# Starting credits for the loop-carried semaphores of the two adjacency sweeps, with their wait thresholds shifted to match

A Trainium2 kernel in raw Bass, reviewed for correctness before it was run.

## The reference

~~~python
import numpy as np
import jax
import jax.numpy as jnp
def _softmax(x, axis=-1):
    return jax.nn.softmax(x, axis=axis)
def _gelu(x):
    return jax.nn.gelu(x, approximate=True)
def _silu(x):
    return jax.nn.silu(x)
def _sigmoid(x):
    return jax.nn.sigmoid(x)
def _layernorm(x, axis=-1, eps=1e-5):
    m = jnp.mean(x, axis=axis, keepdims=True)
    v = jnp.var(x, axis=axis, keepdims=True)
    return (x - m) / jnp.sqrt(v + eps)
def _scatter_add(tgt, idx, src, axis=0):
    return tgt.at[idx].add(src)
def _segment_sum(src, seg, n):
    return jax.ops.segment_sum(src, seg, n)
kernel_name = 'mk_adj_preln_d1_adj_128_6d1711'
def setup_inputs(seed: int = 0):
    np.random.seed(seed)
    _w = jnp.asarray
    def _rec_inputs():
        import jax
        import jax.numpy as jnp
        _gk = jax.random.key(seed)
        x = -9.806e-05 + 1 * jax.random.normal(jax.random.fold_in(_gk, 1), (8192, 128), jnp.float32)
        _w = (1.0 + jnp.arange(8192, dtype=jnp.float32)) ** -0.5
        _w = _w / _w.mean()
        _pij = jnp.clip(0.000488281 * _w[:, None] * _w[None, :], 0.0, 1.0)
        _a = jax.random.uniform(jax.random.fold_in(_gk, 2), (8192, 8192)) < _pij
        _a = jnp.logical_or(_a, jnp.eye(8192, dtype=bool))
        _af = _a.astype(jnp.float32)
        _af = _af * jax.random.uniform(jax.random.fold_in(_gk, 3), (8192, 8192), jnp.float32, 0.05, 1)
        adj = _af
        return x, adj
    x, adj = _rec_inputs()
    def _L0_gnn_setup():
        import jax, jax.numpy as jnp
        import numpy as np
        def _lap_mul(A, x):
            d = 1.0 / jnp.sqrt(jnp.sum(A, axis=-1))
            return d[:, None] * (A @ (d[:, None] * x))
        key = jax.random.key(seed)
        k1, k2, k3, k4, k5, k6 = jax.random.split(key, 6)
        N, D_IN, D_OUT = (4096, 128, 128)
        x = jax.random.normal(k1, (N, D_IN), dtype=jnp.float32)
        A = jax.random.uniform(k2, (N, N), dtype=jnp.float32)
        s1 = 1.0 / np.sqrt(D_IN)
        W1 = jax.random.uniform(k3, (D_IN, D_OUT), minval=-s1, maxval=s1, dtype=jnp.float32)
        b1 = jax.random.uniform(k4, (D_OUT,), minval=-s1, maxval=s1, dtype=jnp.float32)
        W2 = jax.random.uniform(k5, (D_IN, D_OUT), minval=-s1, maxval=s1, dtype=jnp.float32)
        b2 = jax.random.uniform(k6, (D_OUT,), minval=-s1, maxval=s1, dtype=jnp.float32)
        return {'x': x, 'A': A, 'W1': W1, 'b1': b1, 'W2': W2, 'b2': b2, 'sigma': 1, 'k': 4}
    _L0_gnn_all = _L0_gnn_setup()
    _L0_gnn_in = {k: v for k, v in _L0_gnn_all.items() if k in ('W1', 'b1', 'W2', 'b2', )}
    del _L0_gnn_all
    return {
        "x": x,
        "adj": adj,
        "L0_gnn_W1": _L0_gnn_in["W1"],
        "L0_gnn_b1": _L0_gnn_in["b1"],
        "L0_gnn_W2": _L0_gnn_in["W2"],
        "L0_gnn_b2": _L0_gnn_in["b2"],
    }
def reference(x, adj, L0_gnn_W1, L0_gnn_b1, L0_gnn_W2, L0_gnn_b2):
    import jax
    import jax.numpy as jnp
    def _L0_gnn_ref(x, A, W1, b1, W2, b2, sigma, k):
        import jax, jax.numpy as jnp
        import numpy as np
        def _lap_mul(A, x):
            d = 1.0 / jnp.sqrt(jnp.sum(A, axis=-1))
            return d[:, None] * (A @ (d[:, None] * x))
        z = _lap_mul(A, x) @ W1 + b1
        z = jax.nn.leaky_relu(z, negative_slope=0.1)
        sq = jnp.sum(z * z, axis=-1)
        d2 = sq[:, None] + sq[None, :] - 2.0 * (z @ z.T)
        d2 = jnp.maximum(d2, 0.0)
        S = jnp.sqrt(d2 + 1e-10)
        S = jnp.exp(-S / (2.0 * sigma))
        order = jnp.argsort(-S, axis=-1)
        ranks = jnp.argsort(order, axis=-1)
        S = jnp.where(ranks < k, S, 0.0)
        A2 = S + A
        out = _lap_mul(A2, x) @ W2 + b2
        return out
    h = jnp.maximum(_layernorm(x, axis=-1), 0.0)
    x = x + _L0_gnn_ref(h, adj, L0_gnn_W1, L0_gnn_b1, L0_gnn_W2, L0_gnn_b2, 1, 4)
    return x
_drawn_inputs = setup_inputs
def setup_inputs(seed=0):
    import zlib
    import numpy as np
    out = dict(_drawn_inputs(seed))
    spreads = {}
    factors = {}
    for name, (base, spread) in spreads.items():
        noise = np.random.default_rng([zlib.crc32(name.encode()), seed]).standard_normal(out[name].shape)
        drawn = base * np.exp(spread * noise) if base else spread * noise
        out[name] = jnp.asarray(drawn.astype(out[name].dtype))
    for name, factor in factors.items():
        out[name] = (out[name] * factor).astype(out[name].dtype)
    return out
~~~

## The kernel before

This version passed the check below.

~~~python
from contextlib import ExitStack
import concourse.bass as bass
import concourse.mybir as mybir
import numpy as np
P = 128
N = 8192
D = 128
TILES = N // P
SLAB = 512
SLABS = N // SLAB
QT = SLAB // P
QUADS = TILES // QT
GROUPS = 4
SPG = SLABS // GROUPS
QPG = QUADS // GROUPS
RING = 4
BLOCK = QT * SLAB
TOPK = 4
PADT = 2
QUARTER = 2048
QUARTERS = N // QUARTER
EPS_LN = 1e-5
EPS_DIST = 1e-10
SLOPE = 0.1
def build(nc, x, at_blocks, w1, b1, w2, b2, out, w_table):
    f32, bf16, u32 = mybir.dt.float32, mybir.dt.bfloat16, mybir.dt.uint32
    ALU = mybir.AluOpType
    ACT = mybir.ActivationFunctionType
    AX = mybir.AxisListType
    ds = bass.ds
    x_tiles = x.rearrange("(t p) d -> p t d", p=P)
    out_tiles = out.rearrange("(t p) d -> p t d", p=P)
    w_tiles = w_table.rearrange("(t p) d -> p t d", p=P)
    def first_mult(g):
        return QUADS - QPG * g
    def mults_before(g):
        return sum(SPG * QPG * i for i in range(g))
    def sweep2_len(g):
        return QUADS - QPG * g
    def sweep2_before(g):
        return sum(SPG * sweep2_len(i) for i in range(g))
    MULTS1 = mults_before(GROUPS)
    READS1 = SLABS * QUADS
    READS2 = READS1 + sweep2_before(GROUPS)
    MULTS2 = MULTS1 + sweep2_before(GROUPS)
    ADDS = QUADS - 1
    ADD_CREDIT = 3
    MULT_CREDIT = RING
    ctx = ExitStack()
    with ctx:
        def sb(name, shape, dt=f32):
            return ctx.enter_context(nc.sbuf_tensor(name, shape, dt))
        def sem(name):
            return ctx.enter_context(nc.semaphore(name))
        zT = sb("zT", [P, N + PADT * P])
        big_a = sb("big_a", [P, N])
        hw2 = sb("hw2", [P, TILES, D])
        ring = sb("ring", [P, RING, BLOCK])
        big_b = sb("big_b", [P, N])
        nsq = sb("nsq", [P, SLAB + N], bf16)
        hw1 = big_a[:, :].rearrange("p (t d) -> p t d", d=D)
        xn = zT[:, 0:N].rearrange("p (t d) -> p t d", d=D)
        rows = [big_a, big_b]
        acc = big_b[:, 0:BLOCK]
        half = big_b[:, 2048:3072]
        colsum = big_b[:, 3072:3584]
        hs = big_b[:, 3584:4096].rearrange("p (c d) -> p c d", d=D)
        hT = big_b[:, 4096:4608]
        diag = big_b[:, 4608:5120]
        d_row = big_b[:, 5120:5632]
        u_sum = big_b[:, 5632:6144]
        z_pre = big_b[:, 6144:6656]
        zsq = big_b[:, 6656:7168]
        rest = big_b[:, 7168:7680]
        gat = big_a[:, 0:QT * TOPK * D]
        near = big_a[:, 2048:2560]
        oT = big_a[:, 2560:3072]
        xs = big_a[:, 3072:3584]
        mix = big_a[:, 3584:4096]
        outs = big_a[:, 4096:4608]
        sq_hi = sb("sq_hi", [P, SLAB], bf16)
        sq_mid = sb("sq_mid", [P, SLAB], bf16)
        ident = sb("ident", [P, P])
        ones = sb("ones", [P, P])
        neg_ones = sb("neg_ones", [P, P])
        part_rows = sb("part_rows", [P, P], bf16)
        w12 = sb("w12", [P, 2, D])
        b1c = sb("b1c", [P, 1])
        b2row = sb("b2row", [P, D])
        b2all = sb("b2all", [P, D])
        eps_ln = sb("eps_ln", [P, 1])
        eps_dist = sb("eps_dist", [P, 1])
        mean = sb("mean", [P, TILES])
        var = sb("var", [P, TILES])
        rstd = sb("rstd", [P, TILES])
        rowsum = sb("rowsum", [P, TILES])
        root = sb("root", [P, TILES])
        newton = sb("newton", [P, TILES])
        deg = sb("deg", [P, TILES])
        deg2 = sb("deg2", [P, TILES])
        near_sum = sb("near_sum", [P, TILES])
        nsq_col = sb("nsq_col", [P, QT + TILES])
        z2 = sb("z2", [P, 2, P])
        top_v = [sb(f"top_v{u}", [P, 8]) for u in range(2)]
        top_i = [sb(f"top_i{u}", [P, 8], u32) for u in range(2)]
        v_all = sb("v_all", [P, PADT + TILES, TOPK])
        i_all = sb("i_all", [P, PADT + TILES, TOPK], u32)
        kern = sb("kern", [P, TILES, TOPK])
        gather_i = sb("gather_i", [P, QT * TOPK], u32)
        psum = ctx.enter_context(nc.psum_tensor("psum", [P, 8 * SLAB], f32))
        def bank(i, n=1):
            return psum[:, i * SLAB:(i + n) * SLAB]
        row_ps = bank(7)[:, 0:TILES]
        const_made = sem("const_made")
        row0_clear = sem("row0_clear")
        small_loaded = sem("small_loaded")
        x_loaded = sem("x_loaded")
        block_loaded = [sem(f"block_loaded{i}") for i in range(RING)]
        added = sem("added")
        multiplied = sem("multiplied")
        dve_step = sem("dve_step")
        act_step = sem("act_step")
        centred = sem("centred")
        squared = sem("squared")
        var_made = sem("var_made")
        std_made = sem("std_made")
        normed = sem("normed")
        b2_ps = sem("b2_ps")
        h_made = sem("h_made")
        hT_ps = sem("hT_ps")
        hT_made = sem("hT_made")
        hw_ps = sem("hw_ps")
        hw_saved = sem("hw_saved")
        folded = sem("folded")
        rowsum_ps = sem("rowsum_ps")
        rowsum_saved = sem("rowsum_saved")
        root_made = sem("root_made")
        y_made = sem("y_made")
        partial_saved = sem("partial_saved")
        diag_made = sem("diag_made")
        d_row_ps = sem("d_row_ps")
        d_row_made = sem("d_row_made")
        zsq_made = sem("zsq_made")
        sq_ps = sem("sq_ps")
        sq_hi_made = sem("sq_hi_made")
        sq_rest = sem("sq_rest")
        sq_mid_made = sem("sq_mid_made")
        sq_lo_made = sem("sq_lo_made")
        z_step = sem("z_step")
        z_made = sem("z_made")
        z2_made = sem("z2_made")
        score_ps = sem("score_ps")
        score_saved = sem("score_saved")
        clamped = sem("clamped")
        max_found = sem("max_found")
        row_free = sem("row_free")
        top_saved = sem("top_saved")
        kern_made = sem("kern_made")
        sum2_made = sem("sum2_made")
        root2_made = sem("root2_made")
        w_made = sem("w_made")
        w_stored = sem("w_stored")
        gather_i_made = sem("gather_i_made")
        gathered = sem("gathered")
        near_step = sem("near_step")
        near_made = sem("near_made")
        oT_made = sem("oT_made")
        oT_ps = sem("oT_ps")
        xs_loaded = sem("xs_loaded")
        mix_step = sem("mix_step")
        outs_made = sem("outs_made")
        out_stored = sem("out_stored")
        waits_passed = sem("waits_passed")
        CONSTANTS = 16
        GATHERS = QT * TOPK
        ADD_BASE = ADD_CREDIT
        def wait_alone(eng, signal, value):
            eng.wait_ge(signal, value)
            eng.sem_inc(waits_passed, 1)
        block = ctx.enter_context(nc.Block())
        @block.sync
        def _(sp):
            sp.dma_start(xn, x_tiles).then_inc(x_loaded, 16)
            sp.dma_start(w12[:, 0, :], w1).then_inc(small_loaded, 16)
            sp.dma_start(w12[:, 1, :], w2).then_inc(small_loaded, 16)
            sp.dma_start(b1c[:, :], b1.rearrange("(p a) -> p a", a=1)).then_inc(small_loaded, 16)
            sp.wait_ge(row0_clear, 1)
            sp.dma_start(b2row[0:1, :], b2.rearrange("(a d) -> a d", a=1)).then_inc(small_loaded, 16)
            def load(slab, q, slot):
                sp.dma_start(ring[:, slot, :], at_blocks[slab, q, :, :]).then_inc(block_loaded[slot], 16)
            for g in range(GROUPS):
                with sp.Fori(SPG * g, SPG * (g + 1)) as slab:
                    for pos in range(QUADS):
                        if pos < RING:
                            wait_alone(sp, added, slab * ADDS + (ADD_BASE + pos - 3))
                        else:
                            wait_alone(sp, added, slab * ADDS + (ADD_BASE + max(pos - RING, 1)))
                        if g and pos < RING:
                            wait_alone(sp, multiplied, (slab - SPG * g) * (QPG * g)
                                       + (MULT_CREDIT + mults_before(g) - (3 - pos)))
                        elif g and pos - RING >= first_mult(g):
                            wait_alone(sp, multiplied, (slab - SPG * g) * (QPG * g)
                                       + (MULT_CREDIT + mults_before(g) + pos - RING - first_mult(g) + 1))
                        load(slab, (QPG * g + pos) % QUADS, pos % RING)
            sp.wait_ge(added, ADD_BASE + SLABS * ADDS)
            for g in range(GROUPS):
                n = sweep2_len(g)
                with sp.Fori(SPG * g, SPG * (g + 1)) as slab:
                    for pos in range(n):
                        wait_alone(sp, multiplied, (slab - SPG * g) * n
                                   + (MULTS1 + sweep2_before(g) + pos + 1))
                        load(slab, QPG * g + pos, pos % RING)
            for pos in range(RING):
                sp.wait_ge(multiplied, MULTS2 + pos + 1)
                load(0, pos, pos)
            for part in range(GROUPS):
                sp.wait_ge(w_made, part + 1)
                t = slice(part * TILES // GROUPS, (part + 1) * TILES // GROUPS)
                sp.dma_start(w_tiles[:, t, :], hw2[:, t, :]).then_inc(w_stored, 16)
            def last_pass(slab, first):
                for pos in range(RING if first else 0, QUADS):
                    wait_alone(sp, multiplied, slab * QUADS + (MULTS2 + pos + 1))
                    load(slab, pos, pos % RING)
                    if pos == QUADS // 2:
                        if not first:
                            wait_alone(sp, outs_made, slab)
                        sp.dma_start(xs.rearrange("p (c d) -> p c d", d=D),
                                     x_tiles[:, ds(slab * QT, QT), :]).then_inc(xs_loaded, 16)
            last_pass(0, True)
            with sp.Fori(1, SLABS) as slab:
                last_pass(slab, False)
            sp.wait_ge(w_stored, 16 * GROUPS)
            sp.wait_ge(out_stored, 16 * SLABS)
        @block.gpsimd
        def _(pool):
            nc.gpsimd.memset(b2row[:, :], 0.0).then_inc(row0_clear, 1)
            made = [0]
            def constant(ins):
                made[0] += 1
                ins.then_inc(const_made, 1)
                pool.wait_ge(const_made, made[0])
            constant(nc.gpsimd.memset(ident[:, :], 0.0))
            constant(nc.gpsimd.affine_select(out=ident[:, :], in_=ident[:, :], compare_op=ALU.not_equal, fill=1.0,
                                             base=0, pattern=[[-1, P]], channel_multiplier=1))
            constant(nc.gpsimd.memset(ones[:, :], 1.0))
            constant(nc.gpsimd.memset(neg_ones[:, :], -1.0))
            constant(nc.gpsimd.memset(eps_ln[:, :], EPS_LN))
            constant(nc.gpsimd.memset(eps_dist[:, :], EPS_DIST))
            constant(nc.gpsimd.memset(part_rows[:, :], 0.0))
            for r in (0, 32, 64):
                constant(nc.gpsimd.memset(part_rows[r:r + 1, :], 1.0))
            for u in range(2):
                constant(nc.gpsimd.memset(top_v[u][:, :], 0.0))
                constant(nc.gpsimd.memset(top_i[u][:, :], 0))
            constant(nc.gpsimd.memset(zT[:, N:N + PADT * P], 0.0))
            constant(nc.gpsimd.memset(nsq[96:128, :], 0.0))
            assert made[0] == CONSTANTS
            pool.wait_ge(z_made, SLABS)
            for u in range(2):
                nc.gpsimd.tensor_tensor(z2[:, u, :], zT[:, u * P:(u + 1) * P], zT[:, u * P:(u + 1) * P],
                                        ALU.add).then_inc(z2_made, 1)
            with pool.Fori(0, TILES // 2) as pair:
                for u in range(2):
                    pool.wait_ge(row_free, pair * 2 + (u + 1))
                    nc.gpsimd.tensor_copy(v_all[:, ds(pair * 2 + u, 1), :].rearrange("p a k -> p (a k)"),
                                          top_v[u][:, 0:TOPK])
                    nc.gpsimd.tensor_copy(i_all[:, ds(pair * 2 + u, 1), :].rearrange("p a k -> p (a k)"),
                                          top_i[u][:, 0:TOPK])
                    for q in range(QUARTERS):
                        wait_alone(pool, score_saved, pair * (2 * QUARTERS) + (u * QUARTERS + q + 1 + 2))
                        part = rows[u][:, q * QUARTER:(q + 1) * QUARTER]
                        nc.gpsimd.tensor_scalar(part, part, 0.0, None, ALU.min).then_inc(clamped, 1)
                    pool.wait_ge(score_ps, pair * (2 * QUARTERS) + (u + 1) * QUARTERS)
                    zt = zT[:, ds(pair * (2 * P) + (u + 2) * P, P)]
                    nc.gpsimd.tensor_tensor(z2[:, u, :], zt, zt, ALU.add).then_inc(z2_made, 1)
            pool.wait_ge(row_free, TILES + 2)
            for u in range(2):
                nc.gpsimd.tensor_copy(v_all[:, TILES + u, :], top_v[u][:, 0:TOPK]).then_inc(top_saved, 1)
                nc.gpsimd.tensor_copy(i_all[:, TILES + u, :], top_i[u][:, 0:TOPK]).then_inc(top_saved, 1)
            pool.wait_ge(top_saved, 4)
            pool.wait_ge(w_stored, 16 * GROUPS)
            def gathers(slab, first):
                if not first:
                    pool.wait_ge(gathered, slab * (16 * GATHERS))
                    pool.wait_ge(near_made, slab)
                nc.gpsimd.tensor_copy(gather_i[:, :],
                                      i_all[:, ds(slab * QT + PADT, QT), :].rearrange("p a k -> p (a k)")
                                      ).then_inc(gather_i_made, 1)
                wait_alone(pool, gather_i_made, slab + 1)
                for c in range(GATHERS):
                    nc.gpsimd.indirect_dma_start(
                        gat[:, c * D:(c + 1) * D], None, w_table[:, :],
                        bass.IndirectOffsetOnAxis(ap=gather_i[:, c:c + 1], axis=0)).then_inc(gathered, 16)
            gathers(0, True)
            with pool.Fori(1, SLABS) as slab:
                gathers(slab, False)
        @block.scalar
        def _(act):
            act.wait_ge(const_made, CONSTANTS)
            act.wait_ge(centred, 1)
            nc.scalar.activation(big_b[:, :], zT[:, 0:N], ACT.Square).then_inc(squared, 1)
            act.wait_ge(var_made, 1)
            nc.scalar.activation(root[:, :], var[:, :], ACT.Sqrt, bias=eps_ln[:, 0:1],
                                 scale=1.0 / D).then_inc(std_made, 1)
            act.wait_ge(b2_ps, 1)
            nc.scalar.activation(b2all[:, :], bank(4)[:, 0:D], ACT.Copy).then_inc(act_step, 1)
            act.wait_ge(normed, 1)
            with act.Fori(0, SLABS) as b:
                nc.scalar.activation(hs, xn[:, ds(b * QT, QT), :], ACT.Relu).then_inc(h_made, 1)
                act.wait_ge(hT_ps, b + 1)
                nc.scalar.activation(hT, bank(4), ACT.Copy).then_inc(hT_made, 1)
                act.wait_ge(hw_ps, b + 1)
                both = bank(5, 2).rearrange("p (c w d) -> p c w d", c=QT, w=2)
                nc.scalar.activation(hw1[:, ds(b * QT, QT), :], both[:, :, 0, :], ACT.Copy).then_inc(hw_saved, 1)
                nc.scalar.activation(hw2[:, ds(b * QT, QT), :], both[:, :, 1, :], ACT.Copy).then_inc(hw_saved, 1)
            for g in range(GROUPS):
                if g:
                    with act.Fori(SPG * g, SPG * (g + 1)) as slab:
                        act.wait_ge(multiplied, (slab - SPG * g + 1) * (QPG * g)
                                    + (MULT_CREDIT + mults_before(g)))
                        nc.scalar.activation(zT[:, ds(slab * SLAB, SLAB)],
                                             psum[:, ds((slab - SPG * g) * SLAB, SLAB)],
                                             ACT.Copy).then_inc(partial_saved, 1)
                tiles = slice(g * SPG * QT, (g + 1) * SPG * QT)
                act.wait_ge(rowsum_saved, g + 1)
                nc.scalar.activation(root[:, tiles], rowsum[:, tiles], ACT.Sqrt).then_inc(root_made, 1)
            def split_squares(turn):
                act.wait_ge(sq_ps, turn + 1)
                nc.scalar.activation(sq_hi[:, :], bank(5), ACT.Copy)
                nc.scalar.activation(nsq[0:32, ds(turn * SLAB, SLAB)], bank(5)[0:32, :], ACT.Copy)
                nc.scalar.activation(nsq_col[:, ds(turn * QT, QT)], bank(6)[:, 0:QT],
                                     ACT.Copy).then_inc(sq_hi_made, 1)
                act.wait_ge(sq_rest, turn + 1)
                nc.scalar.activation(sq_mid[:, :], rest, ACT.Copy)
                nc.scalar.activation(nsq[32:64, ds(turn * SLAB, SLAB)], rest[32:64, :],
                                     ACT.Copy).then_inc(sq_mid_made, 1)
            with act.Fori(0, SLABS) as slab:
                split_squares(slab)
                act.wait_ge(d_row_ps, slab + 1)
                act.wait_ge(z_made, slab)
                nc.scalar.activation(d_row, bank(4), ACT.Copy).then_inc(d_row_made, 1)
                act.wait_ge(z_made, slab + 1)
                nc.scalar.activation(zsq, zT[:, ds(slab * SLAB, SLAB)], ACT.Square).then_inc(zsq_made, 1)
            split_squares(SLABS)
            act.wait_ge(sq_lo_made, SLABS + 1)
            act.sem_inc(score_saved, 2)
            with act.Fori(0, TILES // 2) as pair:
                for u in range(2):
                    act.wait_ge(row_free, pair * 2 + (u + 1))
                    for q in range(QUARTERS):
                        wait_alone(act, score_ps, pair * (2 * QUARTERS) + (u * QUARTERS + q + 1))
                        nc.scalar.activation(rows[u][:, q * QUARTER:(q + 1) * QUARTER],
                                             bank(4 * (q % 2), 4), ACT.Identity,
                                             bias=nsq_col[:, ds(pair * 2 + (QT + u), 1)]).then_inc(score_saved, 1)
            act.wait_ge(top_saved, 4)
            kv = kern[:, :, :].rearrange("p t k -> p (t k)")
            nc.scalar.activation(kv, v_all[:, PADT:, :].rearrange("p t k -> p (t k)"), ACT.Sqrt,
                                 bias=eps_dist[:, 0:1], scale=-1.0).then_inc(act_step, 1)
            act.wait_ge(act_step, 2)
            nc.scalar.activation(kv, kv, ACT.Exp, scale=-0.5).then_inc(kern_made, 1)
            act.wait_ge(sum2_made, 1)
            nc.scalar.activation(root[:, :], rowsum[:, :], ACT.Sqrt).then_inc(root2_made, 1)
            def store(slab):
                act.wait_ge(outs_made, slab + 1)
                act.dma_start(out_tiles[:, ds(slab * QT, QT), :],
                              outs.rearrange("p (c d) -> p c d", d=D)).then_inc(out_stored, 16)
            with act.Fori(0, SLABS) as slab:
                act.wait_ge(multiplied, (slab + 1) * QUADS + (MULT_CREDIT + MULTS2))
                nc.scalar.activation(oT, bank(0), ACT.Copy).then_inc(oT_made, 1)
                store(slab)
        @block.vector
        def _(dve):
            steps = [0]
            def step(ins):
                steps[0] += 1
                ins.then_inc(dve_step, 1)
                dve.wait_ge(dve_step, steps[0])
            dve.wait_ge(x_loaded, 16)
            step(nc.vector.tensor_reduce(mean[:, :], xn, AX.X, ALU.add))
            step(nc.vector.tensor_scalar(mean[:, :], mean[:, :], 1.0 / D, None, ALU.mult))
            nc.vector.tensor_tensor(xn, xn, mean[:, :].unsqueeze(2).to_broadcast([P, TILES, D]),
                                    ALU.subtract).then_inc(centred, 1)
            dve.wait_ge(squared, 1)
            nc.vector.tensor_reduce(var[:, :], big_b[:, :].rearrange("p (t d) -> p t d", d=D),
                                    AX.X, ALU.add).then_inc(var_made, 1)
            dve.wait_ge(std_made, 1)
            step(nc.vector.reciprocal(rstd[:, :], root[:, :]))
            nc.vector.tensor_tensor(xn, xn, rstd[:, :].unsqueeze(2).to_broadcast([P, TILES, D]),
                                    ALU.mult).then_inc(normed, 1)
            dve.wait_ge(normed, 1)
            dve.sem_inc(added, ADD_CREDIT)
            def inverse_root(dst, src, rt, nt):
                step(nc.vector.reciprocal(dst, rt))
                step(nc.vector.tensor_tensor(nt, dst, dst, ALU.mult))
                step(nc.vector.tensor_tensor(nt, nt, src, ALU.mult))
                step(nc.vector.tensor_scalar(nt, nt, -0.5, 1.5, ALU.mult, ALU.add))
                step(nc.vector.tensor_tensor(dst, dst, nt, ALU.mult))
            for g in range(GROUPS):
                with dve.Fori(SPG * g, SPG * (g + 1)) as slab:
                    def loaded(pos):
                        dve.wait_ge(block_loaded[pos % RING], slab * (16 * QUADS // RING) + 16 * (pos // RING + 1))
                    loaded(0)
                    loaded(1)
                    dve.wait_ge(folded, slab * 2)
                    nc.vector.tensor_tensor(acc, ring[:, 0, :], ring[:, 1, :], ALU.add).then_inc(added, 1)
                    for pos in range(2, QUADS):
                        loaded(pos)
                        dve.wait_ge(added, slab * ADDS + (ADD_BASE + pos - 1))
                        nc.vector.tensor_tensor(acc, acc, ring[:, pos % RING, :], ALU.add).then_inc(added, 1)
                    dve.wait_ge(added, slab * ADDS + (ADD_BASE + ADDS))
                    nc.vector.tensor_tensor(half, acc[:, 0:1024], acc[:, 1024:2048], ALU.add).then_inc(folded, 1)
                    dve.wait_ge(folded, slab * 2 + 1)
                    dve.wait_ge(rowsum_ps, slab)
                    nc.vector.tensor_tensor(colsum, half[:, 0:512], half[:, 512:1024], ALU.add).then_inc(folded, 1)
                tiles = slice(g * SPG * QT, (g + 1) * SPG * QT)
                dve.wait_ge(rowsum_ps, SPG * (g + 1))
                nc.vector.tensor_copy(rowsum[:, tiles], row_ps[:, tiles]).then_inc(rowsum_saved, 1)
                dve.wait_ge(rowsum_saved, g + 1)
                dve.wait_ge(root_made, g + 1)
                inverse_root(deg[:, tiles], rowsum[:, tiles], root[:, tiles], newton[:, tiles])
                dve.wait_ge(hw_saved, 2 * SLABS)
                nc.vector.tensor_tensor(hw1[:, tiles, :], hw1[:, tiles, :],
                                        deg[:, tiles].unsqueeze(2).to_broadcast([P, SPG * QT, D]),
                                        ALU.mult).then_inc(y_made, 1)
            def split_squares(turn):
                dve.wait_ge(sq_hi_made, turn + 1)
                nc.vector.tensor_tensor(rest, bank(5), sq_hi[:, :], ALU.subtract).then_inc(sq_rest, 1)
                dve.wait_ge(sq_mid_made, turn + 1)
                dve.wait_ge(sq_rest, turn + 1)
                nc.vector.tensor_tensor(nsq[64:96, ds(turn * SLAB, SLAB)], rest[64:96, :], sq_mid[64:96, :],
                                        ALU.subtract).then_inc(sq_lo_made, 1)
            for g in range(GROUPS):
                zs = 3 if g else 2
                z0 = sum(SPG * (3 if i else 2) for i in range(g))
                with dve.Fori(SPG * g, SPG * (g + 1)) as slab:
                    at = (slab - SPG * g) * zs + z0
                    zt = zT[:, ds(slab * SLAB, SLAB)]
                    up = psum[:, ds((slab - SPG * g) * SLAB, SLAB)]
                    dve.wait_ge(d_row_ps, slab)
                    nc.vector.tensor_tensor(diag.rearrange("p (c i) -> p c i", c=QT),
                                            ident[:, :].unsqueeze(1).to_broadcast([P, QT, P]),
                                            deg[:, ds(slab * QT, QT)].unsqueeze(2).to_broadcast([P, QT, P]),
                                            ALU.mult).then_inc(diag_made, 1)
                    split_squares(slab)
                    dve.wait_ge(d_row_made, slab + 1)
                    dve.wait_ge(multiplied, (slab - SPG * g + 1) * sweep2_len(g)
                                + (MULT_CREDIT + MULTS1 + sweep2_before(g)))
                    if g:
                        dve.wait_ge(partial_saved, (GROUPS - 1) * SPG)
                        nc.vector.tensor_tensor(u_sum, up, zt, ALU.add).then_inc(z_step, 1)
                        dve.wait_ge(z_step, at + 1)
                        nc.vector.tensor_tensor(z_pre, u_sum, d_row, ALU.mult).then_inc(z_step, 1)
                    else:
                        nc.vector.tensor_tensor(z_pre, up, d_row, ALU.mult).then_inc(z_step, 1)
                    dve.wait_ge(z_step, at + (zs - 1))
                    nc.vector.tensor_scalar(u_sum, z_pre, b1c[:, 0:1], None, ALU.add).then_inc(z_step, 1)
                    dve.wait_ge(z_step, at + zs)
                    nc.vector.scalar_tensor_tensor(zt, u_sum, SLOPE, u_sum, ALU.mult, ALU.max).then_inc(z_made, 1)
            split_squares(SLABS)
            dve.wait_ge(sq_lo_made, SLABS + 1)
            dve.sem_inc(row_free, 2)
            with dve.Fori(0, TILES // 2) as pair:
                for u in range(2):
                    wait_alone(dve, clamped, pair * (2 * QUARTERS) + (u + 1) * QUARTERS)
                    nc.vector.max(top_v[u][:, :], rows[u][:, :]).then_inc(max_found, 1)
                    wait_alone(dve, max_found, pair * 2 + (u + 1))
                    nc.vector.max_index(top_i[u][:, :], top_v[u][:, :], rows[u][:, :]).then_inc(row_free, 1)
            dve.wait_ge(kern_made, 1)
            step(nc.vector.tensor_reduce(near_sum[:, :], kern[:, :, :], AX.X, ALU.add))
            step(nc.vector.tensor_tensor(rowsum[:, :], rowsum[:, :], near_sum[:, :], ALU.add))
            dve.sem_inc(sum2_made, 1)
            dve.wait_ge(root2_made, 1)
            inverse_root(deg2[:, :], rowsum[:, :], root[:, :], newton[:, :])
            for part in range(GROUPS):
                t = slice(part * TILES // GROUPS, (part + 1) * TILES // GROUPS)
                nc.vector.tensor_tensor(hw2[:, t, :], hw2[:, t, :],
                                        deg2[:, t].unsqueeze(2).to_broadcast([P, TILES // GROUPS, D]),
                                        ALU.mult).then_inc(w_made, 1)
            def output(slab, first):
                rows4 = "p (c d) -> p c d"
                dve.wait_ge(gathered, slab * (16 * GATHERS) + 16 * GATHERS)
                g3 = gat.rearrange("p (n d) -> p n d", d=D)
                weights = kern[:, ds(slab * QT, QT), :].rearrange("p t k -> p (t k)")
                nc.vector.tensor_tensor(g3, g3, weights.unsqueeze(2).to_broadcast([P, GATHERS, D]),
                                        ALU.mult).then_inc(near_step, 1)
                dve.wait_ge(near_step, slab + 1)
                nc.vector.tensor_reduce(near.rearrange(rows4, d=D),
                                        gat.rearrange("p (c k d) -> p c d k", k=TOPK, d=D),
                                        AX.X, ALU.add).then_inc(near_made, 1)
                dve.wait_ge(near_made, slab + 1)
                dve.wait_ge(oT_ps, slab + 1)
                nc.vector.tensor_tensor(mix, bank(4), near, ALU.add).then_inc(mix_step, 1)
                dve.wait_ge(mix_step, slab * 3 + 1)
                m3 = mix.rearrange(rows4, d=D)
                nc.vector.tensor_tensor(m3, m3, deg2[:, ds(slab * QT, QT)].unsqueeze(2).to_broadcast([P, QT, D]),
                                        ALU.mult).then_inc(mix_step, 1)
                dve.wait_ge(mix_step, slab * 3 + 2)
                nc.vector.tensor_tensor(m3, m3, b2all[:, :].unsqueeze(1).to_broadcast([P, QT, D]),
                                        ALU.add).then_inc(mix_step, 1)
                dve.wait_ge(mix_step, slab * 3 + 3)
                dve.wait_ge(xs_loaded, slab * 16 + 16)
                if not first:
                    dve.wait_ge(out_stored, slab * 16)
                nc.vector.tensor_tensor(outs, mix, xs, ALU.add).then_inc(outs_made, 1)
            output(0, True)
            with dve.Fori(1, SLABS) as slab:
                output(slab, False)
        @block.tensor
        def _(pe):
            pe.wait_ge(const_made, CONSTANTS)
            pe.wait_ge(small_loaded, 64)
            nc.tensor.matmul(bank(4)[:, 0:D], ones[:, :], b2row[:, :], start=True, stop=True).then_inc(b2_ps, 1)
            pe.wait_ge(act_step, 1)
            pe.sem_inc(multiplied, MULT_CREDIT)
            def prepare(b):
                pe.wait_ge(h_made, b + 1)
                for c in range(QT):
                    ins = nc.tensor.transpose(bank(4)[:, c * P:(c + 1) * P], hs[:, c, :], ident[:, :])
                ins.then_inc(hT_ps, 1)
                pe.wait_ge(hT_made, b + 1)
                for c in range(QT):
                    ins = nc.tensor.matmul(bank(5, 2)[:, c * 2 * D:(c + 1) * 2 * D], hT[:, c * P:(c + 1) * P],
                                           w12[:, :, :].rearrange("p w d -> p (w d)"), start=True, stop=True)
                ins.then_inc(hw_ps, 1)
            def product(dst, weights, q, slot, first, last):
                for c in range(QT):
                    ins = nc.tensor.matmul(dst, weights[:, q * QT + c, :], ring[:, slot, c * SLAB:(c + 1) * SLAB],
                                           start=first and c == 0, stop=last and c == QT - 1)
                ins.then_inc(multiplied, 1)
                return ins
            for g in range(GROUPS):
                if g:
                    pe.wait_ge(y_made, g)
                if g > 1:
                    pe.wait_ge(partial_saved, SPG * (g - 1))
                with pe.Fori(SPG * g, SPG * (g + 1)) as slab:
                    if g == 0:
                        for j in range(SPG):
                            prepare(slab * SPG + j)
                    dst = psum[:, ds((slab - SPG * g) * SLAB, SLAB)]
                    for pos in range(first_mult(g), QUADS):
                        pe.wait_ge(block_loaded[pos % RING], slab * (16 * QUADS // RING) + 16 * (pos // RING + 1))
                        product(dst, hw1, pos - first_mult(g), pos % RING, pos == first_mult(g), pos == QUADS - 1)
                    pe.wait_ge(folded, slab * 2 + 2)
                    for c in range(QT):
                        ins = nc.tensor.matmul(row_ps[:, ds(slab * QT + c, 1)], colsum[:, c * P:(c + 1) * P],
                                               ones[:, 0:1], start=True, stop=True)
                    ins.then_inc(rowsum_ps, 1)
            def squares(turn):
                pe.wait_ge(zsq_made, turn)
                pe.wait_ge(sq_rest, turn)
                nc.tensor.matmul(bank(5), neg_ones[:, :], zsq, start=True, stop=True)
                for c in range(QT):
                    ins = nc.tensor.matmul(bank(6)[:, c:c + 1], zsq[:, c * P:(c + 1) * P], neg_ones[:, 0:1],
                                           start=True, stop=True)
                ins.then_inc(sq_ps, 1)
            pe.wait_ge(y_made, GROUPS)
            pe.wait_ge(partial_saved, SPG * (GROUPS - 1))
            for g in range(GROUPS):
                n = sweep2_len(g)
                r0 = (READS1 + sweep2_before(g)) // RING
                with pe.Fori(SPG * g, SPG * (g + 1)) as slab:
                    dst = psum[:, ds((slab - SPG * g) * SLAB, SLAB)]
                    if g:
                        pe.wait_ge(z_made, slab - (SPG - 1))
                    for pos in range(n):
                        pe.wait_ge(block_loaded[pos % RING],
                                   (slab - SPG * g) * (16 * n // RING) + 16 * (r0 + pos // RING + 1))
                        ins = product(dst, hw1, QPG * g + pos, pos % RING, pos == 0, pos == n - 1)
                        if pos == QPG - 1:
                            squares(slab)
                            pe.wait_ge(diag_made, slab + 1)
                            pe.wait_ge(d_row_made, slab)
                            nc.tensor.matmul(bank(4), ones[:, :], diag, start=True, stop=True).then_inc(d_row_ps, 1)
            squares(SLABS)
            with pe.Fori(0, TILES // 2) as pair:
                for u in range(2):
                    pe.wait_ge(z2_made, pair * 2 + (u + 1))
                    for q in range(QUARTERS):
                        pe.wait_ge(score_saved, pair * (2 * QUARTERS) + (u * QUARTERS + q + 1))
                        for c in range(4):
                            j = q * QUARTER + c * SLAB
                            nc.tensor.matmul(bank(4 * (q % 2) + c), z2[:, u, :], zT[:, j:j + SLAB],
                                             start=True, stop=False)
                        for c in range(4):
                            j = q * QUARTER + c * SLAB
                            ins = nc.tensor.matmul(bank(4 * (q % 2) + c), part_rows[:, :],
                                                   nsq[:, SLAB + j:2 * SLAB + j], start=False, stop=True)
                        ins.then_inc(score_ps, 1)
            def last_pass(slab, first):
                if not first:
                    pe.wait_ge(oT_made, slab)
                for pos in range(QUADS):
                    if first and pos % QPG == 0:
                        pe.wait_ge(w_made, pos // QPG + 1)
                    pe.wait_ge(block_loaded[pos % RING],
                               slab * (16 * QUADS // RING) + 16 * (READS2 // RING + pos // RING + 1))
                    product(bank(0), hw2, pos, pos % RING, pos == 0, pos == QUADS - 1)
                pe.wait_ge(oT_made, slab + 1)
                if not first:
                    pe.wait_ge(outs_made, slab)
                for c in range(QT):
                    ins = nc.tensor.transpose(bank(4)[:, c * P:(c + 1) * P], oT[:, c * P:(c + 1) * P], ident[:, :])
                ins.then_inc(oT_ps, 1)
            pe.wait_ge(score_saved, 2 + TILES * QUARTERS)
            last_pass(0, True)
            with pe.Fori(1, SLABS) as slab:
                last_pass(slab, False)
def kernel(x, adj, L0_gnn_W1, L0_gnn_b1, L0_gnn_W2, L0_gnn_b2):
    import concourse.bacc as bacc
    from concourse.bass_utils import run_bass_kernel_spmd
    at = np.asarray(adj).T.reshape(QUADS, QT, P, SLABS, SLAB)
    at = np.ascontiguousarray(at.transpose(3, 0, 2, 1, 4)).reshape(SLABS, QUADS, P, BLOCK)
    arrays = {
        "x": np.ascontiguousarray(x), "at_blocks": at,
        "w1": np.ascontiguousarray(L0_gnn_W1), "b1": np.ascontiguousarray(L0_gnn_b1),
        "w2": np.ascontiguousarray(L0_gnn_W2), "b2": np.ascontiguousarray(L0_gnn_b2),
    }
    nc = bacc.Bacc("TRN2", target_bir_lowering=False, num_devices=1)
    f32 = mybir.dt.float32
    aps = {k: nc.dram_tensor(k, list(a.shape), f32, kind="ExternalInput").ap() for k, a in arrays.items()}
    out = nc.dram_tensor("out", [N, D], f32, kind="ExternalOutput").ap()
    w_table = nc.dram_tensor("w_table", [N, D], f32, kind="Internal").ap()
    build(nc, **aps, out=out, w_table=w_table)
    r = run_bass_kernel_spmd(nc, [arrays], core_ids=[0])
    return r.results[0]["out"]
~~~

## The change

Several waits inside the loops had a threshold of zero on their first trip, because nothing precedes slab 0. The change gives each of those semaphores a starting credit, so that every in-loop wait has a threshold of at least one and is met by a real increment. `TURN = 1` is added to `folded`, `sq_rest`, `z_made`, `zsq_made`, `d_row_made`, `rowsum_ps` and `d_row_ps`, each by the engine that also produces its later increments. `ADD_CREDIT` goes from 3 to 4, so that even the first block load waits for the Vector engine. The dataflow, the buffers and the arithmetic stay as they were.

~~~diff
--- before.py
+++ after.py
@@ -43,10 +43,11 @@
     READS1 = SLABS * QUADS
     READS2 = READS1 + sweep2_before(GROUPS)
     MULTS2 = MULTS1 + sweep2_before(GROUPS)
     ADDS = QUADS - 1
-    ADD_CREDIT = 3
+    ADD_CREDIT = 4
     MULT_CREDIT = RING
+    TURN = 1
     ctx = ExitStack()
     with ctx:
         def sb(name, shape, dt=f32):
             return ctx.enter_context(nc.sbuf_tensor(name, shape, dt))
@@ -254,9 +255,9 @@
                 constant(nc.gpsimd.memset(top_i[u][:, :], 0))
             constant(nc.gpsimd.memset(zT[:, N:N + PADT * P], 0.0))
             constant(nc.gpsimd.memset(nsq[96:128, :], 0.0))
             assert made[0] == CONSTANTS
-            pool.wait_ge(z_made, SLABS)
+            pool.wait_ge(z_made, SLABS + TURN)
             for u in range(2):
                 nc.gpsimd.tensor_tensor(z2[:, u, :], zT[:, u * P:(u + 1) * P], zT[:, u * P:(u + 1) * P],
                                         ALU.add).then_inc(z2_made, 1)
             with pool.Fori(0, TILES // 2) as pair:
@@ -295,8 +296,10 @@
             with pool.Fori(1, SLABS) as slab:
                 gathers(slab, False)
         @block.scalar
         def _(act):
+            for signal in (zsq_made, d_row_made):
+                act.sem_inc(signal, TURN)
             act.wait_ge(const_made, CONSTANTS)
             act.wait_ge(centred, 1)
             nc.scalar.activation(big_b[:, :], zT[:, 0:N], ACT.Square).then_inc(squared, 1)
             act.wait_ge(var_made, 1)
@@ -329,18 +332,18 @@
                 nc.scalar.activation(sq_hi[:, :], bank(5), ACT.Copy)
                 nc.scalar.activation(nsq[0:32, ds(turn * SLAB, SLAB)], bank(5)[0:32, :], ACT.Copy)
                 nc.scalar.activation(nsq_col[:, ds(turn * QT, QT)], bank(6)[:, 0:QT],
                                      ACT.Copy).then_inc(sq_hi_made, 1)
-                act.wait_ge(sq_rest, turn + 1)
+                act.wait_ge(sq_rest, turn + 1 + TURN)
                 nc.scalar.activation(sq_mid[:, :], rest, ACT.Copy)
                 nc.scalar.activation(nsq[32:64, ds(turn * SLAB, SLAB)], rest[32:64, :],
                                      ACT.Copy).then_inc(sq_mid_made, 1)
             with act.Fori(0, SLABS) as slab:
                 split_squares(slab)
-                act.wait_ge(d_row_ps, slab + 1)
-                act.wait_ge(z_made, slab)
+                act.wait_ge(d_row_ps, slab + 1 + TURN)
+                act.wait_ge(z_made, slab + TURN)
                 nc.scalar.activation(d_row, bank(4), ACT.Copy).then_inc(d_row_made, 1)
-                act.wait_ge(z_made, slab + 1)
+                act.wait_ge(z_made, slab + 1 + TURN)
                 nc.scalar.activation(zsq, zT[:, ds(slab * SLAB, SLAB)], ACT.Square).then_inc(zsq_made, 1)
             split_squares(SLABS)
             act.wait_ge(sq_lo_made, SLABS + 1)
             act.sem_inc(score_saved, 2)
@@ -370,8 +373,10 @@
                 store(slab)
         @block.vector
         def _(dve):
             steps = [0]
+            for signal in (folded, sq_rest, z_made):
+                dve.sem_inc(signal, TURN)
             def step(ins):
                 steps[0] += 1
                 ins.then_inc(dve_step, 1)
                 dve.wait_ge(dve_step, steps[0])
@@ -400,21 +405,21 @@
                     def loaded(pos):
                         dve.wait_ge(block_loaded[pos % RING], slab * (16 * QUADS // RING) + 16 * (pos // RING + 1))
                     loaded(0)
                     loaded(1)
-                    dve.wait_ge(folded, slab * 2)
+                    dve.wait_ge(folded, slab * 2 + TURN)
                     nc.vector.tensor_tensor(acc, ring[:, 0, :], ring[:, 1, :], ALU.add).then_inc(added, 1)
                     for pos in range(2, QUADS):
                         loaded(pos)
                         dve.wait_ge(added, slab * ADDS + (ADD_BASE + pos - 1))
                         nc.vector.tensor_tensor(acc, acc, ring[:, pos % RING, :], ALU.add).then_inc(added, 1)
                     dve.wait_ge(added, slab * ADDS + (ADD_BASE + ADDS))
                     nc.vector.tensor_tensor(half, acc[:, 0:1024], acc[:, 1024:2048], ALU.add).then_inc(folded, 1)
-                    dve.wait_ge(folded, slab * 2 + 1)
-                    dve.wait_ge(rowsum_ps, slab)
+                    dve.wait_ge(folded, slab * 2 + 1 + TURN)
+                    dve.wait_ge(rowsum_ps, slab + TURN)
                     nc.vector.tensor_tensor(colsum, half[:, 0:512], half[:, 512:1024], ALU.add).then_inc(folded, 1)
                 tiles = slice(g * SPG * QT, (g + 1) * SPG * QT)
-                dve.wait_ge(rowsum_ps, SPG * (g + 1))
+                dve.wait_ge(rowsum_ps, SPG * (g + 1) + TURN)
                 nc.vector.tensor_copy(rowsum[:, tiles], row_ps[:, tiles]).then_inc(rowsum_saved, 1)
                 dve.wait_ge(rowsum_saved, g + 1)
                 dve.wait_ge(root_made, g + 1)
                 inverse_root(deg[:, tiles], rowsum[:, tiles], root[:, tiles], newton[:, tiles])
@@ -425,9 +430,9 @@
             def split_squares(turn):
                 dve.wait_ge(sq_hi_made, turn + 1)
                 nc.vector.tensor_tensor(rest, bank(5), sq_hi[:, :], ALU.subtract).then_inc(sq_rest, 1)
                 dve.wait_ge(sq_mid_made, turn + 1)
-                dve.wait_ge(sq_rest, turn + 1)
+                dve.wait_ge(sq_rest, turn + 1 + TURN)
                 nc.vector.tensor_tensor(nsq[64:96, ds(turn * SLAB, SLAB)], rest[64:96, :], sq_mid[64:96, :],
                                         ALU.subtract).then_inc(sq_lo_made, 1)
             for g in range(GROUPS):
                 zs = 3 if g else 2
@@ -435,15 +440,15 @@
                 with dve.Fori(SPG * g, SPG * (g + 1)) as slab:
                     at = (slab - SPG * g) * zs + z0
                     zt = zT[:, ds(slab * SLAB, SLAB)]
                     up = psum[:, ds((slab - SPG * g) * SLAB, SLAB)]
-                    dve.wait_ge(d_row_ps, slab)
+                    dve.wait_ge(d_row_ps, slab + TURN)
                     nc.vector.tensor_tensor(diag.rearrange("p (c i) -> p c i", c=QT),
                                             ident[:, :].unsqueeze(1).to_broadcast([P, QT, P]),
                                             deg[:, ds(slab * QT, QT)].unsqueeze(2).to_broadcast([P, QT, P]),
                                             ALU.mult).then_inc(diag_made, 1)
                     split_squares(slab)
-                    dve.wait_ge(d_row_made, slab + 1)
+                    dve.wait_ge(d_row_made, slab + 1 + TURN)
                     dve.wait_ge(multiplied, (slab - SPG * g + 1) * sweep2_len(g)
                                 + (MULT_CREDIT + MULTS1 + sweep2_before(g)))
                     if g:
                         dve.wait_ge(partial_saved, (GROUPS - 1) * SPG)
@@ -506,8 +511,10 @@
             with dve.Fori(1, SLABS) as slab:
                 output(slab, False)
         @block.tensor
         def _(pe):
+            for signal in (rowsum_ps, d_row_ps):
+                pe.sem_inc(signal, TURN)
             pe.wait_ge(const_made, CONSTANTS)
             pe.wait_ge(small_loaded, 64)
             nc.tensor.matmul(bank(4)[:, 0:D], ones[:, :], b2row[:, :], start=True, stop=True).then_inc(b2_ps, 1)
             pe.wait_ge(act_step, 1)
@@ -540,16 +547,16 @@
                     dst = psum[:, ds((slab - SPG * g) * SLAB, SLAB)]
                     for pos in range(first_mult(g), QUADS):
                         pe.wait_ge(block_loaded[pos % RING], slab * (16 * QUADS // RING) + 16 * (pos // RING + 1))
                         product(dst, hw1, pos - first_mult(g), pos % RING, pos == first_mult(g), pos == QUADS - 1)
-                    pe.wait_ge(folded, slab * 2 + 2)
+                    pe.wait_ge(folded, slab * 2 + 2 + TURN)
                     for c in range(QT):
                         ins = nc.tensor.matmul(row_ps[:, ds(slab * QT + c, 1)], colsum[:, c * P:(c + 1) * P],
                                                ones[:, 0:1], start=True, stop=True)
                     ins.then_inc(rowsum_ps, 1)
             def squares(turn):
-                pe.wait_ge(zsq_made, turn)
-                pe.wait_ge(sq_rest, turn)
+                pe.wait_ge(zsq_made, turn + TURN)
+                pe.wait_ge(sq_rest, turn + TURN)
                 nc.tensor.matmul(bank(5), neg_ones[:, :], zsq, start=True, stop=True)
                 for c in range(QT):
                     ins = nc.tensor.matmul(bank(6)[:, c:c + 1], zsq[:, c * P:(c + 1) * P], neg_ones[:, 0:1],
                                            start=True, stop=True)
@@ -561,17 +568,17 @@
                 r0 = (READS1 + sweep2_before(g)) // RING
                 with pe.Fori(SPG * g, SPG * (g + 1)) as slab:
                     dst = psum[:, ds((slab - SPG * g) * SLAB, SLAB)]
                     if g:
-                        pe.wait_ge(z_made, slab - (SPG - 1))
+                        pe.wait_ge(z_made, slab - (SPG - 1) + TURN)
                     for pos in range(n):
                         pe.wait_ge(block_loaded[pos % RING],
                                    (slab - SPG * g) * (16 * n // RING) + 16 * (r0 + pos // RING + 1))
                         ins = product(dst, hw1, QPG * g + pos, pos % RING, pos == 0, pos == n - 1)
                         if pos == QPG - 1:
                             squares(slab)
                             pe.wait_ge(diag_made, slab + 1)
-                            pe.wait_ge(d_row_made, slab)
+                            pe.wait_ge(d_row_made, slab + TURN)
                             nc.tensor.matmul(bank(4), ones[:, :], diag, start=True, stop=True).then_inc(d_row_ps, 1)
             squares(SLABS)
             with pe.Fori(0, TILES // 2) as pair:
                 for u in range(2):
~~~

## The check

The check is the build for the chip, then a run in the instruction-level simulator with its race detector on. The run must end, and the outputs must be finite and agree with the reference within bounds. The ways it can end:

A. it passes
B. a data race: two accesses to the same memory (SBUF, PSUM or DRAM) that nothing orders, a PSUM bank conflict among them
C. a semaphore race: a wait that different increments can meet, or an increment or clear that is not ordered with a wait and can change what the wait sees
D. deadlock or hang: instructions wait on each other for ever, whether the build finds the cycle, the simulator stops, or the run times out
E. NaN or inf turns up in an output or on the way
F. wrong values: finite, but they differ from the reference by more than the check allows
G. a read of memory that was never written or still holds another tile's data, or an access out of bounds
H. the build refuses the kernel: no space, an operand or instruction that the hardware rules do not allow, or a check of the builder such as low-precision accumulation
I. the chip stops the program with an error

## The review, before the run

The change touches only semaphore values. The risks are a wait left unshifted, a credit from the wrong engine, a credit unordered with later increments, and a new circular wait.

**Waits per credited semaphore (16 slabs, TURN = 1)**
- `folded`: Vector gives the credit and both increments per slab. Vector waits `slab * 2 + TURN`, then `slab * 2 + 1 + TURN`; PE waits `slab * 2 + 2 + TURN`. In slab 0 these are 1 (credit), 2 (`half`) and 3 (`colsum`). Slab 1 begins at 3, so `acc` is rewritten only after the fold.
- `rowsum_ps`: PE credit and PE increments. Vector waits `slab + TURN` before rewriting `colsum`, then `SPG * (g + 1) + TURN`, which is 5, 9, 13 and 17. PE delivers exactly 17.
- `sq_rest`: Vector credit, 17 increments. ScalarE and Vector wait `turn + 1 + TURN`; PE waits `turn + TURN`. `squares(1)` needs 2, which is the first `rest`. The final turn needs 18 on ScalarE and Vector, and 18 arrive.
- `zsq_made`: ScalarE credit. `squares(turn)` waits `turn + TURN`; the final call needs 17, and 1 + 16 arrive.
- `d_row_made`: ScalarE credit. PE waits `slab + TURN` before overwriting bank 4; Vector waits `slab + 1 + TURN`.
- `d_row_ps`: PE credit. Vector waits `slab + TURN` before rewriting `diag`; ScalarE waits `slab + 1 + TURN`.
- `z_made`: Vector credit. ScalarE waits `slab + TURN` and `slab + 1 + TURN`. PE waits `slab - (SPG - 1) + TURN`, which at slab 4 is 2 and means slab 0 is done, as before. Pool waits `SLABS + TURN` = 17, the exact total.

No other line waits on these seven semaphores, so none was left unshifted.

**`added`**
`ADD_BASE` follows `ADD_CREDIT`, so thresholds and credit move together. SP's first four waits in slab 0 become 1, 2, 3 and 4, all met by the single `dve.sem_inc(added, ADD_CREDIT)`. In slab 1, position 0 waits 15 + 1 = 16 = 4 + 12. Twelve adds are then done, so position 12 in slot 0 has been read. Positions 1 to 3 match adds 13 to 15. The closing wait is 4 + 240 = 244, which arrives.

**Deadlock**
The first load now waits for the Vector credit after `normed`. That point depends on `x_loaded`, `squared` and `std_made`. SP issues the `x` load before any ring load, and none of the three needs the ring. The seven other credits come first in their engine's stream, behind no wait.

**Semaphore races**
Every credit comes from the engine that makes all later increments of that semaphore, and it precedes them in program order. No two engines feed one of these counters. The Trainium skill's PSUM page says an increment on a sequencer-only instruction does not prove that earlier engine work completed. That does no harm here: the seven credits have no work before them and claim none, and the `added` credit follows `dve.wait_ge(normed, 1)`. The earlier version already used this pattern for `added`, `multiplied`, `row_free` and `score_saved`, with a step of 4 for `multiplied`.

**Data races and PSUM banks**
Each shifted wait names the same producing instruction as before, so the order on `acc`, `colsum`, `diag`, `d_row`, `zsq`, `rest`, `zT` and the banks is unchanged. Slot 0's first load has only gained an ordering edge. The first `squares(0)` reads the old contents of `zsq`, written by the Square pass over `big_b`, and its result lands in padding, as before.

**Build and numerics**
No tensor, semaphore, shape or dtype changes. The wait expressions differ only by constants. `signal` is a plain local name. No value can change.

**Least trusted place:** the bare `sem_inc` credits at the head of the three engine streams, if the detector or instruction fusion treats them differently from the later credits. Even fused into the next instruction they would only come later and block nothing.

Chances: A 0.93, B 0.01, C 0.03, D 0.01, E 0.002, F 0.006, G 0.002, H 0.008, I 0.002.

Forecast: A.

## The result

The version passed the check.

## Which parts matter

Each of these was run through the same check:

- the change without its part at lines 299 to 342 (from `act.wait_ge(const_made, CONSTANTS)`) of the kernel before: deadlocked ("DeadlockException: Deadlock detected! / simulate(): machine quiescent with 9 timeline(s) still parked — deadlock: /   core 0 I-1434: parked on SemWait { wait: SyncWait { sync_type: semaphore, id: 139, ant_name: Some("z_made"), wait_mode: sem_ge_imm, wait_value: Some(17), wait_reg: None }, receive_overhead_ns: 35 }")
- the change without its part at lines 374 to 416 (from `def step(ins):`) of the kernel before: failed with a data race ("RaceCondition: Single-core race (core 0) / WRITE(big_b) without proper synchronization with prior op READ(big_b) which is PE instruction #34, but this WRITE is only synchronized with PE instructions through #0. / Prior Instruction I-2902 :  PE Matmult out=[dt.float32@psum_set:R[PE_tmp_2900][[4096, 128], [1, 1]]] in=[dt.float32@ones_set:[[128, 128], [1, 1]], dt.float32@big_b_set+3072:[[8192, 128], [1, 128]]] start_tensor_calc=True stop_tensor_calc=True tile_size=(128, 128) tile_position=(0, 0) ")
- the change without its part at lines 550 to 573 (from `pe.wait_ge(zsq_made, turn)`) of the kernel before: failed with a data race ("RaceCondition: Single-core race (core 0) / READ(big_b) without proper synchronization with prior op WRITE(big_b) which is Activation instruction #90, but this READ is only synchronized with Activation instructions through #83. / Prior Instruction I-1839 : ACT Activation out=[dt.float32@big_b_set+6656:[[8192, 128], [1, 512]]] in=[dt.float32@zT_set:R[Activation_tmp_1837][[8448, 128], [1, 512]], 0, 1, 0] func=ActivationFunctionType.Square  update:S[zsq_made]++1")

## Why

The change passes because credit and threshold move by the same amount everywhere. A wait that named the k-th increment of a semaphore still names it once the counter starts at 1 and the wait asks for k + 1. The three runs with a part left out break that match in three ways.

**`zsq_made`, credit missing.** Without the ScalarE part, `zsq_made` starts at 0 while PE still runs `pe.wait_ge(zsq_made, turn + TURN)`. In `squares(0)` PE waits for 1 before it issues the matmuls that end in `.then_inc(sq_ps, 1)`. On ScalarE, `split_squares(0)` waits `sq_ps` at 1 ahead of the Square that would raise `zsq_made`. Each stands in front of what the other needs. The run deadlocked. The waiter in its message, on `z_made` at 17, is Pool's `SLABS + TURN`, a wait downstream of that cycle; the cycle itself is read from the code. In the full version ScalarE's credit lets `squares(0)` past that wait.

**`rowsum_ps`, credit present but wait unshifted.** Without the first Vector part, PE still gives its credit, while Vector waits `rowsum_ps` at `slab`. In slab 1 that is 1, which the credit alone meets. `folded` has also lost its credit, so PE's wait for 3 in slab 0 is met only by slab 1's `half`. PE can then read slab 0's `colsum` while Vector overwrites it.

The message fits. Offset 3072 of `big_b` is `colsum`. Counting from one, and only matmuls and transposes, the `b2` product is 1 and four `prepare` calls add 32, so number 34 is slab 0's first row-sum matmul. The write was ordered only "through #0". With `slab + TURN`, slab 1 asks for 2, which is slab 0's row sums.

**`zsq_made` and `sq_rest`, PE unshifted.** Without the PE part from `squares` on, `squares(1)` waits for 1 on both, and the credits meet both. Nothing then orders it after slab 0's Square.

The ScalarE activations count out: 3 at the start, 64 in the 16-trip loop, then 1 + 5 + 5 + 5 for the groups, which makes 83. Five in `split_squares(0)`, then `d_row`, then the Square give 90. The message names exactly #90, at offset 6656, which is `zsq`, and ordering only through #83. With `turn + TURN`, turn 1 needs 2, the slab 0 Square.

**Totals.** `z_made` ends at 1 + 16 = 17, which Pool asks for. `rowsum_ps` ends at 17, the value of the last group's wait. `sq_rest` ends at 1 + 17 = 18, the last turn's value. No threshold exceeds what arrives.

**`added`.** `ADD_BASE = ADD_CREDIT` shifts every threshold together. The credit comes after `dve.wait_ge(normed, 1)`, and nothing before that needs the ring, so holding the first load closes no cycle.

**Not settled.** Left-out runs of the `added` credit, of Pool's wait, of PE's `folded` wait and of the later Vector waits are not shown. The version before passed the same check, so no run shows that the credits were needed for it.

## On a chip

No run on a chip is shown. The simulator pass leaves open whether the bare `sem_inc` credits behave the same there. The PSUM page of the Trainium skill says an increment on a sequencer-only instruction does not show that earlier engine work is complete, and by the code the seven new credits stand for no earlier work.

## The review in hindsight

The forecast was right. The deciding step was the table of waits per semaphore, closed by "No other line waits on these seven semaphores, so none was left unshifted." The runs with parts left out show that this was the right question: each failure is a credit without its shift or a shift without its credit. The review's value for `squares(1)`, "needs 2, which is the first `rest`", is one of the margins that the third run removes; the race it reported is on `zsq`, which `zsq_made` guards.

The least trusted place did not fail in the version that passed. The review pointed at the bare `sem_inc` instructions themselves. The runs that failed did so where one engine's credit meets another engine's threshold, on `zsq_made` and `rowsum_ps`. The review said each wait names the same producer as before, but it did not say that a credit with an unshifted wait can give a data race one trip later, on the reused `colsum` or `zsq`, while a shift without its credit can give a deadlock at trip 0, as on `zsq_made`, or be met late by a later increment, as on `folded`.

## What to carry to other kernels

When a semaphore gets a starting credit, list every wait on it over all engines and check that each threshold moved by the same amount. A shifted wait whose credit is missing can deadlock on its first trip, as PE and ScalarE did here. A credit whose wait was not shifted frees that wait early by the size of the credit, and in the second and third runs it appeared as a data race on a buffer reused in the next trip. The waiter named in a deadlock message may be downstream, so find the cycle in the code.
